# A change to a kernel

A Trainium2 kernel in raw Bass. Each change is traced through the code before it is run; then its result is given, and at the end why.

## The inputs

From the reference program:

~~~python
kernel_name = 'mk_hybrid_d1_jaxref_r8_f778f1'
~~~

The reference program's inputs, by name, type and shape:

~~~text
L0_attn_a_x: float32 [1, 1024, 256]
L0_attn_a_Win: float32 [12320, 256]
L0_attn_a_Wout: float32 [256, 2048]
L0_attn_a_A_log: float32 [32]
L0_attn_a_dt_bias: float32 [32]
L0_attn_a_conv_w_x: float32 [32, 64, 4]
L0_attn_a_conv_w_b: float32 [32, 128, 4]
L0_attn_a_conv_w_c: float32 [32, 128, 4]
L0_attn_b_in_proj_w: float32 [256, 1344]
L0_attn_b_conv_w: float32 [768, 4]
L0_attn_b_conv_b: float32 [768]
L0_attn_b_A_log: float32 [64]
L0_attn_b_D: float32 [64]
L0_attn_b_dt_bias: float32 [64]
L0_attn_b_norm_w: float32 [512]
L0_attn_b_out_proj_w: float32 [512, 256]
L0_ffn_wa: float32 [256, 16]
L0_ffn_rg: float32 [16, 256, 128]
L0_ffn_rgb: float32 [16, 128]
L0_ffn_rw1: float32 [16, 256, 128]
L0_ffn_rb1: float32 [16, 128]
L0_ffn_rw2: float32 [16, 128, 256]
L0_ffn_rb2: float32 [16, 256]
L0_ffn_sg: float32 [2, 256, 128]
L0_ffn_sgb: float32 [2, 128]
L0_ffn_sw1: float32 [2, 256, 128]
L0_ffn_sb1: float32 [2, 128]
L0_ffn_sw2: float32 [2, 128, 256]
L0_ffn_sb2: float32 [2, 256]
~~~

## The kernel

This version passes the check below. Parts that the changes do not touch are left out, as marked.

~~~python
from contextlib import ExitStack
import numpy as np
import concourse.bass as bass
from concourse import mybir
from concourse.alu_op_type import AluOpType as ALU
ACT = mybir.ActivationFunctionType
F32 = mybir.dt.float32
F32R = mybir.dt.float32r
F16 = mybir.dt.float16
BF16 = mybir.dt.bfloat16
I32 = mybir.dt.int32
AX_X = mybir.AxisListType.X
P = 128
T, D = 1024, 256
NC = T // P
KD = D // P
TAPS = 4
NS = 128
BANK = 512
# ... lines 20 to 23 left out
HB, PB = 64, 8
# ... lines 25 to 28 left out
SUB = P // 2
# ... lines 30 to 39 left out
E, F, SH = 16, 128, 2
# ... lines 41 to 43 left out
CHOICES = 2
LISTS = CHOICES * NC
BLOCKS = (CHOICES * T - E) // P + E
LISTED = BLOCKS + 1
PADS = 6
RING = 4
GROUPED = 4
DENSE = CHOICES * T // P
UPS = 8
SETTLED = E - 1
# ... lines 54 to 69 stand in the diff
    return ap[:, c * P:(c + 1) * P]
BUSY_NORM = ((12, 4, 4, 0), (5, 5, 5, 0), (45, 5, 5, 0), (5, 5, 5, 0))
BUSY_NARROW = (4, 2, 6, 2)
# ... lines 73 to 76 left out
    def wait_ge(self, sem, value):
        if value > self.reached.get(sem.name, 0):
            self.engine.wait_ge(sem, value)
            self.reached[sem.name] = value
# ... lines 81 to 156 left out
PLACE_FROM = {("ln", 2, 0): 0, "cumhT": 2}
def places():
    at, had, place, ahead = 0, {}, {}, {}
    for u in FILLED:
        at = PLACE_FROM.get(u, at) % 4
        place[u], ahead[u], had[at] = at, had.get(at), u
        at += 1
    return place, ahead
PLACE, AHEAD = places()
# ... lines 166 to 170 left out
TILE_E = [PAIRS * TILES_A, PAIRS * TILES_A + 2 * SH + 2 + 2 * XT]
# ... lines 172 to 176 left out
LIGHT_B = (1, 2, 3, 4, 5)
# ... lines 178 to 192 left out
    for base in TILE_E:
# ... lines 194 to 199 left out
    for row in ROWS:
# ... lines 201 to 207 left out
                   "hi3", "lo0", "lo1", "lo2", "lo"]}
DECAY_POOL = ["u", "um1", "err", "sum", "corr", "dt", "a", "floor", "quant", "hi", "lo", "dtl", "wd0", "wd", "dec",
              "elo2a", "elo2"]
# ... lines 211 to 217 stand in the diff
def n_decay(side, name):
    return (len(DECAY_DVE["a"]) if side == "b" else 0) + DECAY_DVE[side].index(name) + 1
def n_decay_pool(name):
# ... lines 221 to 223 left out
def n_router(n, name):
    return len(ROUTER) * n + ROUTER.index(name) + 1
PLACES = [(p, half) for half in range(2) for p in range(SH)]
STEPS = PLACES
# ... lines 228 to 234 stand in the diff
 wb0 cb nw dskip ci_st ci0 ci1 ci2 mv0 mv1 mv2
 const zero ln_stat ln_mean ln_eps ln_rstd ln_v ln_hi unit proj dve_done act_done hi split narrow
 tap0 tap term light silu z decay decay_act expo expo_sel expd ud state square sq_sum nrm normed decay_pool nar_zero ln_bias
 tables pads biasT biasT_s owned owned_s ringw0 ringw1 ringw2 ringw3 ringw4 ringw5 ringw6 ringw7 gelu hid down router res x_sh x_y x_out ranked marked listed
 blk_t blk_ht blk_up blk_gelu blk_hid blk_dn blk_y blk_o blk_r blk_w
 bconst cw_half fixed pad piece masked masked_p y_zero gated_hi gated_lo wo_hi wo_lo out_split heads ud_b st_half tile_y y_out squared gates rms x_b x_a x_s out_lo x_lo sq_acc sq""".split()
def hybrid_block(nc, io):
    with ExitStack() as ctx:
        def sb(name, shape, dtype=F32):
            return ctx.enter_context(nc.sbuf_tensor(name, shape, dtype))
        sem = Sems(nc, ctx, SEMS)
# ... lines 246 to 248 left out
        ident = sb("ident", [P, P])
        tri = sb("tri", [P, P])
        ones = sb("ones", [P, P])
        revidx = sb("revidx", [P, E])
        neghalf = sb("neghalf", [P, 2 * NC])
        wa_e = sb("wa_e", [P, KD, E])
        gb = sb("gb", [P, EXPERTS])
# ... lines 256 to 262 stand in the diff
        bn6 = sb("bn6", [P, NC, 6])
        bn2 = sb("bn2", [P, NC, 2])
        rstd = sb("rstd", [P, NC])
        eps_rstd = sb("eps_rstd", [P, NC])
        nbias = sb("nbias", [P, NC])
        bcast = [sb(f"bcast{i}", [P, T])[:, :] for i in range(4)]
        narrow_rows = bcast[3]
# ... lines 270 to 275 left out
        psum = ctx.enter_context(nc.psum_tensor("psum", [P, 8 * BANK], F32))
# ... lines 277 to 282 left out
        arena = sb("arena", [P, ARENA])
        def lay_out(**sizes):
            at, out = 0, {}
# ... lines 286 to 310 left out
        term_a = v[:, NC // 2:NC, :].rearrange("p c d -> p (c d)")
        def term_of(j, i):
# ... lines 313 to 319 stand in the diff
        assert EXPERTS * WORDS + KD * STRETCH + 2 * F + D + 2 * F == 18944
        w_e = G_["w"].rearrange("p (s n) -> p s n", s=EXPERTS)
        aff, key = (G_[n].rearrange("p (e c) -> p e c", c=NC) for n in ("aff", "key"))
        S_e = G_["S"].rearrange("p (e c) -> p e c", c=NC)
        one = G_["one"].rearrange("p (k e c) -> p k e c", k=CHOICES, c=NC)
# ... lines 325 to 332 stand in the diff
        token, result = G_["token"].bitcast(I32), G_["result"].bitcast(I32)
        counted, done_a, done_b = (G_[n].rearrange("p (i e) -> p i e", i=2) for n in ("nb", "pa", "pb"))
        gate_e = G_["yT"][:, STRETCH:STRETCH + 3 * BANK].rearrange("p (r t) -> p r t", r=3)
        hid_e = G_["yT"][:, STRETCH - 2 * BANK:STRETCH].rearrange("p (r t) -> p r t", r=2)
        bias_rows, b2_rows = G_["rows"][0:EXPERTS, 0:2 * F], G_["rows"][0:EXPERTS, 2 * F:2 * F + D]
        gathered = bcast[0].rearrange("p (r d) -> p r d", r=RING)
        given = bcast[1].rearrange("p (r d) -> p r d", r=RING)
        hT_e = G_["hT"].rearrange("p (k t) -> p k t", k=KD)
        yT_e = G_["yT"].rearrange("p (k t) -> p k t", k=KD)
        gate_b, hid_b = (G_[n].rearrange("p (r n) -> p r n", r=2) for n in ("gate_b", "hid_b"))
# ... lines 343 to 396 left out
        def bank_of(unit):
            at = 4 + PLACE[unit]
            return psum[:, at * BANK:(at + 1) * BANK]
# ... lines 400 to 406 stand in the diff
        turn_bank = psum[:, 7 * BANK:8 * BANK]
        ranks = rank_bank[:, 0:NC * E].rearrange("p (c e) -> p e c", e=E)
        counts = rank_bank[:, NC * E:(NC + 1) * E]
        def result_rows(k, q):
            at = k * T + 2 * q * P
            return scratch_y[at:at + 2 * P, :].rearrange("(c p) d -> p c d", c=2)
# ... lines 413 to 422 left out
        def sync_program(sp):
# ... lines 424 to 469 left out
            def load_experts(name, first, last):
                i = first - SH if first >= SH else E
                es = slice(i, i + last - first)
                for k in range(KD):
                    for g, up in enumerate(("wg", "wu")):
                        at = (2 * k + g) * F
                        load(name, w_e[:, first:last, at:at + F], io[up][es, :, k, :].rearrange("e p f -> p e f"))
                load(name, w_e[:, first:last, 2 * KD * F:WORDS], io["wd"][es].rearrange("e f d -> f e d"))
            def first_experts(n):
                if n == 0:
# ... lines 480 to 486 left out
                    on.wait_ge(sem["dve_done"], N_DVE["F", PAIRS - 1, 1])
# ... lines 488 to 494 left out
            def experts(n):
# ... lines 496 to 507 left out
                for r in range(RING):
                    on.wait_ge(sem[f"sct{r}"], 16 * n_given(n, DENSE - 1, r))
                for q in range(NC // 2):
                    load(f"yl{q}", y_e[:, 0, 2 * q:2 * q + 2, :], result_rows(0, q))
            def copy_weights(n):
                done = BLOCKS * n
                on.wait_ge(sem["router"], n_router(n, "at_w"))
# ... lines 515 to 523 left out
                        on.wait_ge(sem["blk_ht"], DENSE * n + j - RING + 1)
# ... lines 525 to 531 left out
                on.wait_ge(sem["down"], len(STEPS))
# ... lines 533 to 584 left out
        def tensor_program(pe):
# ... lines 586 to 605 left out
            def layer_norm(k, q):
                bank = open_bank(("ln", k, q))
                if k == 2:
                    on.wait_ge(sem["x_sh"], NC // 2)
                keep_busy(bank, BUSY_NORM[k][q])
                for c in (2 * q, 2 * q + 1):
                    on.wait_ge(sem["ln_v"], NC * k + c + 1)
                    on.wait_ge(sem["ident"], 16)
                    for i in range(KD):
                        at = (c % 2) * KD + i
# ... lines 616 to 624 left out
            def narrow_half(k, units, n, half):
# ... lines 626 to 630 left out
                for o, (q, (i, j)) in enumerate((q, p) for q in range(KD) for p in PRODUCTS):
                    at = (i * KD + q) * HB
# ... lines 633 to 669 left out
            def first_layer():
# ... lines 671 to 722 left out
                def project_out(units):
                    for unit in units:
# ... lines 725 to 729 left out
                        _, g, q, dh = unit
# ... lines 731 to 737 left out
                def last_split_out():
# ... lines 739 to 742 left out
                    for i in range(GROUP):
                        for c in range(NC):
                            for n, (iw, ih) in enumerate(PRODUCTS):
                                m = pe.matmul(psum[:, c * D:(c + 1) * D],
                                              gated_parts(i)[:, ih, c // 4, c % 4 * P:(c % 4 + 1) * P],
                                              split_down[:, i, iw], start=(i == 0 and c % 2 == 0 and n == 0), stop=False,
                                              skip_group_check=True)
                    m.then_inc(sem["out_split"], 1)
                def last_out(i):
                    j = PAIRS - GROUP + i
                    on.wait_ge(sem["dve_done"], N_DVE["F", j, 1])
# ... lines 754 to 803 left out
            def experts(n):
                k, first = 2 * n + 1, TILE_E[n]
                def up(s, parts=(0, 1)):
                    p, half = STEPS[s]
                    if s >= 2:
                        on.wait_ge(sem["hid"], len(STEPS) * n + s - 1)
                    elif n == 0:
                        on.wait_ge(sem["x_s"], 2 * s + 2)
                    else:
                        on.wait_ge(sem["y_out"], 2 * XT)
                        on.wait_ge(sem["rms"], 1)
                    for part in parts:
                        product(wide_of(s)[:, part * BANK:(part + 1) * BANK], first + 2 * p + part, half, k)
                def out_cols(c):
                    return psum[:, 4 * BANK + c * D:4 * BANK + (c + 1) * D]
                def down(s, chunks=range(NC // 2)):
                    p, half = STEPS[s]
                    on.wait_ge(sem["hid"], len(STEPS) * n + s + 1)
                    on.wait_ge(sem["act_done"], N_ACT["narT", n])
                    on.wait_ge(sem["dve_done"], N_DVE["nar1", n])
                    if half == 1:
                        on.wait_ge(sem["router"], n_router(n, "result"))
# ... lines 826 to 830 left out
                    if i == NC // 2 - 1:
                        m.then_inc(sem["down"], 1)
                def rank():
                    on.wait_ge(sem["tables"], N_TABLES)
                    on.wait_ge(sem["router"], n_router(n, "mask"))
                    for s in range(1, NC + 1):
                        at = (NC - s) * E
                        pe.matmul(rank_bank[:, 0:(NC + 1) * E], ones16[:, :], mask16[:, at:at + (NC + 1) * E],
                                  start=(s == 1), stop=False, skip_group_check=True)
                    pe.matmul(rank_bank[:, 0:NC * E], tri16[:, :], mask, start=False, stop=True,
                              skip_group_check=True).then_inc(sem["ranked"], 1)
# ... lines 842 to 851 stand in the diff
                    on.wait_ge(sem["ub"], 16)
                    for i, columns in enumerate((gb, ub)):
                        m = pe.transpose(turn_bank[0:EXPERTS, i * F:(i + 1) * F], columns[:, :], ident[:, :])
                    m.then_inc(sem["biasT"], 1)
                def own_biases():
                    on.wait_ge(sem["router"], n_router(n, "whose"))
                    on.wait_ge(sem["hid"], len(STEPS) * (n + 1))
                    on.wait_ge(sem["b2"], 16 * (n + 1))
                    for g in range(2):
                        pe.matmul(own_bank[:, g * LISTED:(g + 1) * LISTED], bias_rows[0:E, g * F:(g + 1) * F],
                                  whose[0:E, :], start=True, stop=True, skip_group_check=True)
                    for k2 in range(KD):
                        m = pe.matmul(own_bank[:, (2 + k2) * LISTED:(3 + k2) * LISTED], chunk(b2_rows, k2), whose,
                                      start=True, stop=True, skip_group_check=True)
                    m.then_inc(sem["owned"], 1)
                def turn_in(i):
# ... lines 868 to 876 stand in the diff
                    done = BLOCKS * n
                    slot_w, bank = ring_up[:, j % UPS, :], up_banks[j % 2]
                    on.wait_ge(sem[f"ringw{j % UPS}"], 16 * n_ringed(n, j))
                    on.wait_ge(sem["blk_ht"], DENSE * n + min(j + 1, DENSE))
                    on.wait_ge(sem["pads"], PADS * (n + 1))
                    if j >= 2:
                        on.wait_ge(sem["blk_hid"], done + j - 1)
                    for g in range(2):
                        for i in range(KD):
                            m = pe.matmul(bank[:, g * F:(g + 1) * F], slot_w[:, (2 * i + g) * F:(2 * i + g + 1) * F],
                                          hT_e[:, i, bass.ds(at, P)], start=(i == 0), stop=(i == KD - 1),
                                          skip_group_check=True)
                    m.then_inc(sem["blk_up"], 1)
                def block_down(j):
                    done = BLOCKS * n
                    slot_w = ring_down[:, j % RING, :]
# ... lines 893 to 902 stand in the diff
                    on.wait_ge(sem["blk_y"], BLOCKS * n + i + SETTLED + 1)
                    on.wait_ge(sem["x_sh"], NC // 2 * (n + 1))
                    on.wait_ge(sem["blk_r"], DENSE * n + i)
                    for dh in range(KD):
                        m = pe.transpose(row_bank[:, dh * P:(dh + 1) * P], yT_e[:, dh, i * P:(i + 1) * P], ident[:, :])
                    m.then_inc(sem["blk_o"], 1)
                head(E, k, narrow_units(n), 2 * n + 1, lambda: up(0))
                up(1)
                turn_biases()
                down(0)
# ... lines 913 to 921 stand in the diff
                for j in range(BLOCKS + 2):
                    if j < BLOCKS:
                        if j % GROUPED == 0:
                            at = block_values(at_s, mybir.EngineType.PE, j, 0, DENSE * P,
                                              "a place in the sorted rows, capped at their end")
# ... lines 927 to 941 stand in the diff
                    if n == BESIDE:
                        on.wait_ge(sem["dve_done"], N_DVE["ln", 2, 3])
                        on.wait_ge(sem["act_done"], N_ACT["dt1", "b"])
                    elif not before:
                        on.wait_ge(sem["blk_y"], BLOCKS)
                        on.wait_ge(sem["blk_r"], DENSE)
# ... lines 948 to 977 left out
                def add_states(c):
                    on.wait_ge(sem["ud_b"], c + 1)
                    on.wait_ge(sem["act_done"], N_ACT["Bs", 1])
                    for n in (2 * c, 2 * c + 1):
                        if n < STATES:
                            rs = slice(n % 2 * SUB, (n % 2 + 1) * SUB)
                            bank = open_bank(("add", n))
                            pe.matmul(bank, chunk(B["Bs"], c)[rs], ud_b[rs, c % 2, :], start=True, stop=True).then_inc(
# ... lines 986 to 1104 left out
        def scalar_program(act):
# ... lines 1106 to 1160 left out
            def first_layer():
# ... lines 1162 to 1218 left out
                def gated_hi(j):
                    on.wait_ge(sem["dve_done"], N_DVE["F", j, 1])
# ... lines 1221 to 1305 left out
            def expert_weights(n, p):
                first, slot = TILE_E[n], w_e[:, p]
# ... lines 1308 to 1311 left out
            def experts(n):
                k, first = 2 * n + 1, TILE_E[n]
                def gelu(s):
# ... lines 1315 to 1317 left out
                    if s >= 3:
                        on.wait_ge(sem["hid"], len(STEPS) * n + s - 2)
                    act.activation(gate_e[:, s % 3, :], wide_of(s)[:, 0:BANK], ACT.Gelu,
                                   bias=gb[:, E + p:E + p + 1]).then_inc(sem["gelu"], 1)
                def block_gelu(j):
                    done = BLOCKS * n
                    on.wait_ge(sem["blk_up"], done + j + 1)
                    if j >= 2:
                        on.wait_ge(sem["blk_hid"], done + j - 1)
                    act.activation(gate_b[:, j % 2, :], up_banks[j % 2][:, 0:F], ACT.Gelu,
# ... lines 1328 to 1335 stand in the diff
                    on.wait_ge(sem["biasT"], n + 1)
                    act.copy(bias_rows, turn_bank[0:EXPERTS, 0:2 * F]).then_inc(sem["biasT_s"], 1)
# ... lines 1338 to 1341 left out
                act.activation(aff, bank_of(unit)[:, 0:NC * E].rearrange("p (c e) -> p e c", c=NC), ACT.Exp,
# ... lines 1343 to 1348 left out
                act.copy(G_["own"], own_bank).then_inc(sem["owned_s"], 1)
                on.wait_ge(sem["owned_s"], n + 1)
                on.wait_ge(sem["router"], n_router(n, "at_s"))
                for j in range(BLOCKS + 1):
                    if j < BLOCKS:
                        block_gelu(j)
                    if j >= 1:
                        if (j - 1) % GROUPED == 0:
                            at = block_values(at_s, mybir.EngineType.Activation, j - 1, 0, DENSE * P,
                                              "a place in the sorted rows, capped at their end")
                        block_out(j - 1, at[(j - 1) % GROUPED])
                for r in range(RING):
                    on.wait_ge(sem[f"sct{r}"], 16 * n_given(n, DENSE - 1, r))
                for q in range(NC // 2):
                    act.dma_start(y_e[:, 1, 2 * q:2 * q + 2, :], result_rows(1, q)).then_inc(sem[f"yl{q}"], 16)
            def second_layer():
# ... lines 1365 to 1367 left out
                def first_tap(i):
# ... lines 1369 to 1375 left out
                    if i in LIGHT_B:
                        far, place = TAPS - 1, LIGHT_B.index(i)
                        if place >= TERMS_B:
                            on.wait_ge(sem["light"], n_light_b(LIGHT_B[place - TERMS_B]))
# ... lines 1380 to 1486 left out
        def vector_program(dve):
# ... lines 1488 to 1519 left out
            def add_out(units):
                for unit in units:
# ... lines 1522 to 1527 left out
                    _, g, q, dh = unit
# ... lines 1529 to 1603 left out
            def first_layer():
# ... lines 1605 to 1629 left out
                def mask(j, g, q):
# ... lines 1631 to 1739 left out
            def experts(n):
                k, first = 2 * n + 1, TILE_E[n]
                def hidden(s):
                    p, half = STEPS[s]
                    on.wait_ge(sem["proj"], n_proj(first + 2 * p + 1, half))
                    on.wait_ge(sem["gelu"], len(STEPS) * n + s + 1)
                    on.wait_ge(sem["ub"], 16)
                    if s >= 2:
                        on.wait_ge(sem["down"], len(STEPS) * n + s - 1)
# ... lines 1749 to 1755 left out
                def after(name):
                    on.wait_ge(sem["router"], n_router(n, name))
                def first_best(i, tag):
                    dve.tensor_reduce(best[:, i], by_chunk(aff), AX_X, ALU.min).then_inc(sem["router"], 1)
                    after("max" + tag)
                    dve.tensor_tensor(key, aff, over_e(best[:, i]), ALU.is_equal).then_inc(sem["router"], 1)
# ... lines 1762 to 1764 left out
                                      ALU.mult).then_inc(sem["router"], 1)
                    after("key" + tag)
                    dve.tensor_reduce(G_["km"], by_chunk(key), AX_X, ALU.max).then_inc(sem["router"], 1)
                    after("km" + tag)
                    dve.tensor_tensor(one[:, i], key, over_e(G_["km"]), ALU.is_equal).then_inc(sem["router"], 1)
                    after("one" + tag)
                def route_first():
                    on.wait_ge(sem["act_done"], N_ACT["narT", n])
                    dve.tensor_scalar(aff, aff, 1.0, FARTHEST, ALU.add, ALU.min).then_inc(sem["router"], 1)
# ... lines 1774 to 1776 left out
                                             op1=ALU.add).then_inc(sem["router"], 1)
# ... lines 1778 to 1782 left out
                                      ALU.add).then_inc(sem["router"], 1)
                def shares():
                    dve.reciprocal(G_["best"], G_["best"]).then_inc(sem["router"], 1)
                    after("each")
                    dve.tensor_tensor(G_["den"], best[:, 0], best[:, 1], ALU.add).then_inc(sem["router"], 1)
                    after("sum")
                    dve.reciprocal(G_["den"], G_["den"]).then_inc(sem["router"], 1)
                    after("share")
                    dve.tensor_tensor(share, best, G_["den"].unsqueeze(1).to_broadcast([P, CHOICES, NC]),
                                      ALU.mult).then_inc(sem["router"], 1)
                def places():
                    def at(ap, back=0):
                        return ap[:, :, 8 - back:8 - back + E]
                    on.wait_ge(sem["ranked"], n + 1)
                    dve.tensor_copy(counted[:, 1, 8:8 + E], counts).then_inc(sem["router"], 1)
                    dve.tensor_scalar(counted[:, 0, 8:8 + E], counts, P / 2 - 0.5, ROUND_P, ALU.add, ALU.add).then_inc(
                        sem["router"], 1)
                    after("up")
                    dve.tensor_scalar(counted[:, 0, 8:8 + E], counted[:, 0, 8:8 + E], ROUND_P, None,
                                      ALU.subtract).then_inc(sem["router"], 1)
                    after("count")
                    for src, dst, back in ((counted, done_a, 1), (done_a, done_b, 2), (done_b, done_a, 4),
                                           (done_a, done_b, 8)):
                        dve.tensor_tensor(at(dst), at(src), at(src, back), ALU.add).then_inc(sem["router"], 1)
                        after(f"by{back}" if back < 8 else "ends")
                    dve.scalar_tensor_tensor(out=G_["st"], in0=done_b[:, 1, 8:8 + E], scalar=-1.0,
                                             in1=counted[:, 1, 8:8 + E], op0=ALU.add,
                                             op1=ALU.subtract).then_inc(sem["router"], 1)
                    after("starts")
                    dve.tensor_tensor(S_e, ranks, spread(G_["st"], NC),
                                      ALU.add).then_inc(sem["router"], 1)
                    after("place")
                    dve.tensor_tensor(picked, one, S_e.unsqueeze(1).to_broadcast([P, CHOICES, E, NC]),
                                      ALU.mult).then_inc(sem["router"], 1)
                    after("picked")
# ... lines 1818 to 1838 stand in the diff
                        sem["router"], 1)
                    after("second")
                    dve.tensor_tensor(token, list_bank, G_["flag"], ALU.add).then_inc(sem["router"], 1)
                    dve.tensor_copy(result, list_bank).then_inc(sem["router"], 1)
# ... lines 1843 to 1846 left out
                def owners():
                    dve.tensor_tensor(before_b, spread(floors[0:E, :], E),
                                      done_b[0:E, 0, 8:8 + E].unsqueeze(1).to_broadcast([E, LISTED, E]),
                                      ALU.is_ge).then_inc(sem["router"], 1)
                    after("before")
                    dve.tensor_reduce(nth, before_b, AX_X, ALU.add).then_inc(sem["router"], 1)
                    after("nth")
                    dve.tensor_scalar(nth, nth, E - 1.0, None, ALU.min).then_inc(sem["router"], 1)
                    after("capped")
                    dve.tensor_scalar(at_w, nth[0:1, :], float(WORDS), float(ROUTED_FROM), ALU.mult, ALU.add).then_inc(
                        sem["router"], 1)
                    dve.tensor_scalar(whose[0:E, :], nth, lane[0:E, 0:1], None, ALU.is_equal).then_inc(sem["router"], 1)
                def skips():
                    dve.tensor_tensor(G_["spare"], counted[:, 0, 8:8 + E], counted[:, 1, 8:8 + E],
                                      ALU.subtract).then_inc(sem["router"], 1)
                    after("spare")
                    dve.tensor_tensor(before_b, before_b, G_["spare"][0:E, :].unsqueeze(1).to_broadcast([E, LISTED, E]),
                                      ALU.mult).then_inc(sem["router"], 1)
                    after("skipped")
                    dve.tensor_reduce(skipped, before_b, AX_X, ALU.add).then_inc(sem["router"], 1)
                    after("less")
                    dve.tensor_tensor(at_f, floors[0:E, :], skipped, ALU.subtract).then_inc(sem["router"], 1)
                    after("from")
# ... lines 1870 to 1876 stand in the diff
                    on.wait_ge(sem["blk_gelu"], done + j + 1)
                    on.wait_ge(sem["owned_s"], n + 1)
                    if j >= 2:
                        on.wait_ge(sem["blk_dn"], done + j - 1)
                    dve.scalar_tensor_tensor(out=hid_b[:, j % 2, :], in0=up_banks[j % 2][:, F:2 * F],
                                             scalar=owned[:, 1, j:j + 1], in1=gate_b[:, j % 2, :], op0=ALU.add,
                                             op1=ALU.mult).then_inc(sem["blk_hid"], 1)
                def weights_in(j, at):
                    if j >= RING:
                        on.wait_ge(sem["blk_dn"], BLOCKS * n + j - RING + 1)
                    dve.tensor_copy(ring_down[:, j % RING, :], down_e[:, bass.ds(at, D)]).then_inc(sem["blk_w"], 1)
                def rows_out(i):
                    on.wait_ge(sem["blk_o"], DENSE * n + i + 1)
                    if i >= RING:
                        on.wait_ge(sem[f"sct{i % RING}"], 16 * n_given(n, i - RING, i % RING))
# ... lines 1892 to 1902 stand in the diff
                narrowed()
                route_first()
# ... lines 1905 to 1907 left out
                hidden(2)
                tokens()
# ... lines 1910 to 1931 stand in the diff
                        shares()
                    if j in ADD_V_AT:
                        add_v(ADD_V_AT.index(j))
                    if j in ADD_SHARED_AT:
                        add_shared(ADD_SHARED_AT.index(j))
# ... lines 1937 to 1939 left out
                    for q in range(NC // 2):
                        add_experts(1, q)
            def add_experts(n, q):
# ... lines 1943 to 1948 stand in the diff
                            on.wait_ge(sem["x_y"], NC * n + c + 1)
                        dve.scalar_tensor_tensor(out=x[:, c, :], in0=y_e[:, i, c, :], scalar=share[:, i, c:c + 1],
                                                 in1=x[:, c, :], op0=ALU.mult, op1=ALU.add).then_inc(
# ... lines 1952 to 1956 left out
            def second_layer():
# ... lines 1958 to 1972 left out
                def second_piece(hl, name):
                    on.wait_ge(sem["piece"], hl + 1)
                    dve.tensor_tensor(pieces[:, :, hl, 1, :], bank_of(name).rearrange("p (q t) -> p q t", t=P),
                                      pieces[:, :, hl, 0, :].bitcast(F32), ALU.subtract).then_inc(sem["dve_done"], 1)
# ... lines 1977 to 2005 left out
                def mask(k):
                    for j in by_dve(k):
                        buf = expo_buf(k, j)
                        on.wait_ge(sem["act_done"], N_ACT["D", 4 * k + j])
# ... lines 2010 to 2109 left out
        def gpsimd_program(pool):
# ... lines 2111 to 2128 left out
            def select(r3, fill):
                return pool.affine_select(out=r3, in_=r3, compare_op=ALU.is_ge, fill=fill, base=0,
                                          pattern=[[0, NC], [1, P]], channel_multiplier=-1)
            def first_layer():
# ... lines 2133 to 2193 left out
                def softplus_out():
# ... lines 2195 to 2198 left out
                    pool.tensor_scalar(s["dec"], s["t2"], 1.0, None, ALU.subtract).then_inc(sem["decay_pool"], 1)
                    after("um1")
                    pool.tensor_tensor(s["t1"], s["dec"], s["t1"], ALU.subtract).then_inc(sem["decay_pool"], 1)
# ... lines 2202 to 2209 left out
                    pool.tensor_tensor(s["dt"], s["t0"], s["t1"], ALU.subtract).then_inc(sem["decay_pool"], 1)
                def log_decay():
# ... lines 2212 to 2223 left out
                    pool.tensor_scalar(s["hi"], s["t1"], QUANTUM, None, ALU.subtract).then_inc(sem["decay_pool"], 1)
                    after("hi")
                    pool.tensor_tensor(s["lo"], s["t0"], s["hi"], ALU.subtract).then_inc(sem["decay_pool"], 1)
                def factors():
# ... lines 2228 to 2231 left out
                    pool.tensor_tensor(s["wd"], s["tothi"], s["cumhi"], ALU.subtract).then_inc(sem["decay_pool"], 1)
# ... lines 2233 to 2291 left out
            def expert_weights(n, p):
                slot = w_e[:, p]
# ... lines 2294 to 2296 left out
            def experts(n):
                def clear_pads():
# ... lines 2299 to 2301 left out
                        pool.memset(ap[:, :, 0:8], 0.0).then_inc(sem["pads"], 1)
                    pool.memset(hT_e[:, :, DENSE * P:], 0.0).then_inc(sem["pads"], 1)
                    on.wait_ge(sem["unit"], N_FILLED["narT", n])
# ... lines 2305 to 2311 stand in the diff
                    pool.indirect_dma_start(gathered[:, i % RING, :], None, scratch_v,
                                            bass.IndirectOffsetOnAxis(token[:, i:i + 1], 0)).then_inc(
                                                sem[f"gth{i % RING}"], 16)
                def scatter(i):
                    on.wait_ge(sem["blk_r"], DENSE * n + i + 1)
                    pool.indirect_dma_start(scratch_y, bass.IndirectOffsetOnAxis(result[:, i:i + 1], 0),
                                            given[:, i % RING, :], None).then_inc(sem[f"sct{i % RING}"], 16)
# ... lines 2319 to 2326 left out
                on.wait_ge(sem["router"], n_router(n, "token"))
                for i in range(DENSE):
                    gather(i)
                on.wait_ge(sem["router"], n_router(n, "result"))
                for i in range(DENSE):
                    scatter(i)
            def fixed(part):
                done = [(0, 11, 5)[part]]
                def after():
                    done[0] += 1
                    on.wait_ge(sem["bconst"], done[0])
                def select(out, compare, fill, base, pattern, step):
                    pool.affine_select(out=out, in_=out, compare_op=compare, fill=fill, base=base, pattern=pattern,
                                       channel_multiplier=step).then_inc(sem["bconst"], 1)
# ... lines 2341 to 2366 left out
            def second_layer():
# ... lines 2368 to 2386 left out
                def mask(k):
                    for j in range(4):
                        if j not in by_dve(k):
                            buf = expo_buf(k, j)
                            on.wait_ge(sem["act_done"], N_ACT["D", 4 * k + j])
# ... lines 2392 to 2426 left out
            pool.memset(neghalf[:, :], -0.5).then_inc(sem["const"], 1)
            pool.memset(narrow_flat[:, :].bitcast(F32), 0.0).then_inc(sem["nar_zero"], 1)
# ... lines 2429 to 2435 stand in the diff
                          allow_small_or_imprecise_dtypes=True).then_inc(sem["tables"], 1)
            first_layer()
# ... lines 2438 to 2447 left out
def kernel(**inputs):
# ... lines 2449 to 2468 left out
    def up(routed, shared):
        return np.concatenate([routed, shared]).reshape(EXPERTS, KD, P, F).transpose(0, 2, 1, 3)
# ... lines 2471 to 2505 left out
~~~

## The check

Each version is built for the chip and then run in the instruction-level simulator with its race detector on. The run must end, and the outputs must be finite and agree with the reference within bounds. A version can fail by a data race, a semaphore race, a deadlock, NaN or inf, wrong values, a read of memory that it has not written, or a refusal by the build. The simulator fills memory that was never written with NaN and refuses most reads of bytes that still belong to an earlier tile. The race detector takes semaphore waits and drains, with what follows from them, as order. Queue order serves between TensorE's matmuls and transposes, except in the row-tile case below; on another engine it does not order a compute instruction's write after an earlier compute instruction's read, whatever the distance. It also counts as data races, when nothing orders them, two engines on one PSUM bank and 32-partition quadrant, reads included; two matmuls from different row tiles of one tiling mode into one bank and quadrant; and two Pool instructions in which different Q7 cores both read or both write the same 16 partitions, the cores being counted from each operand's start partition. A wait on an engine's compute instruction covers its earlier compute instructions. Most reads of SBUF or PSUM bytes last written under another tensor's name are refused, padding included.

## Change 1, to the kernel above

~~~diff
--- before.py
+++ after.py
@@ -54,16 +54,16 @@
 CONSTANTS_AT = (6, 8, 10, 13, 18)
 WORDS = 2 * KD * F + D
 ROUTED_FROM = SH * WORDS
-ROUND_P = 1.5 * 2.0 ** 30
+ROUND_P, ROUND_SUB = 1.5 * 2.0 ** 30, 1.5 * 2.0 ** 29
 FARTHEST = 1.6e38
 N_LOADS = (20, 30)
-N_TABLES = 6
+N_TABLES = 7
 DECAY_FLOOR = -105.0
 QUANTUM = 1.5 * 2.0 ** 13
 MASKED = -30000.0
 PRODUCTS = ((0, 0), (1, 0), (0, 1))
 def turned_after(j):
-    return [1] if j == 0 else [2, 3] if j == 1 else [j + 2] if j + 2 < DENSE else []
+    return [j + 2] if j + 2 < DENSE else []
 def spread(ap, n):
     return ap.unsqueeze(len(ap.shape)).to_broadcast([*ap.shape, n])
 def chunk(ap, c):
@@ -211,7 +211,7 @@
 DECAY_ACT = {"a": ["alog", "eexp", "ln", "elo", "eneg", "ehi", "wd", "dec"], "b": ["alog", "eexp", "ln", "inv"]}
 ROUTER = ["inc", "max1", "eq1", "key1", "km1", "one1", "aff2", "max2", "eq2", "key2", "km2", "one2", "mask"]
 ROUTER += ["members", "up", "count", "by1", "by2", "by4", "ends", "starts"]
-ROUTER += ["place", "picked", "slot", "high", "base", "mark", "row", "hot0", "hot1", "second", "token", "result"]
+ROUTER += ["place", "picked", "slot", "high", "base", "mark", "row", "hot", "second", "token", "result"]
 ROUTER += ["before", "nth", "capped", "at_w", "whose", "spare", "skipped", "less", "from", "at_s"]
 ROUTER += ["each", "sum", "share", "parts"]
 FIELDS = ("dt", "t1", "hi", "cumlo", "tothi", "totlo", "t0", "t2", "t3", "lo", "cumhi", "wd", "dec")
@@ -228,7 +228,7 @@
 STEP_OF = {place: s for s, place in enumerate(PLACES)}
 SHARES_AT = 3
 ADD_V_AT = (1, 2, 3, 4)
-ADD_SHARED_AT = (5, 6, 7, 8)
+ADD_SHARED_AT = (None, None, 7, 8)
 NARROW_AT = 12
 SEMS = """x0 x1 x2 x3 x4 x5 x6 x7 ident tri rev cw wdt dtb alog wa0 wa1 wo0 scratch
  row0 row1 row2 row3 wsh wrt wae gb ub b2 v_st yl0 yl1 yl2 yl3 gth0 gth1 gth2 gth3 sct0 sct1 sct2 sct3
@@ -256,7 +256,8 @@
         ub = sb("ub", [P, EXPERTS])
         tri16 = sb("tri16", [P, P], BF16)
         ones16 = sb("ones16", [P, P], BF16)
-        column = sb("column", [P, P], F16)
+        column = sb("column", [P, SUB], F16)
+        halves = sb("halves", [P, P // SUB * DENSE])
         person = sb("person", [P, LISTS])
         floors = sb("floors", [P, LISTED])
         lane = sb("lane", [P, 1])
@@ -313,7 +314,7 @@
             return y2 if (j, i) == (0, LIGHT[1]) else term_a
         STRETCH = DENSE * P + P
         G_ = lay_out(w=EXPERTS * WORDS, hT=KD * STRETCH, rows=2 * F + D, gate_b=2 * F, wout=XT * D, yT=KD * STRETCH,
-                     hid_b=2 * F, mark=LISTS * DENSE // 2, aff=NC * E, key=NC * E, one=CHOICES * NC * E, mask=NC * E,
+                     hid_b=2 * F, mark=LISTS * DENSE, aff=NC * E, key=NC * E, one=CHOICES * NC * E, mask=NC * E,
                      S=NC * E, own=4 * LISTED, best=LISTS, km=NC, den=NC, share=LISTS, slot=LISTS,
                      high=LISTS, base=LISTS, row=LISTS, nb=2 * (8 + E), pa=2 * (8 + E), pb=2 * (8 + E), st=E,
                      spare=E, token=DENSE, result=DENSE, flag=DENSE)
@@ -325,8 +326,8 @@
         picked = bcast[3][:, T - CHOICES * NC * E:T].rearrange("p (k e c) -> p k e c", k=CHOICES, c=NC)
         mask16 = G_["mask"].bitcast(BF16)
         mask = mask16[:, NC * E:2 * NC * E]
-        mark = G_["mark"].bitcast(F16).rearrange("p (i b) -> p i b", b=DENSE)
-        hot = bcast[2].bitcast(F16).rearrange("p (i r) -> p i r", r=P)
+        mark = G_["mark"].bitcast(F16).rearrange("p (i b) -> p i b", b=P // SUB * DENSE)
+        hot = bcast[2].bitcast(F16)[:, 0:LISTS * SUB].rearrange("p (i r) -> p i r", r=SUB)
         best = G_["best"].rearrange("p (k c) -> p k c", k=CHOICES)
         share = G_["share"].rearrange("p (k c) -> p k c", k=CHOICES)
         slot = G_["slot"].rearrange("p (k c) -> p k c", k=CHOICES)
@@ -400,7 +401,8 @@
         def wide_of(turn):
             return wide[turn % 2]
         up_banks = [psum[:, i * BANK:i * BANK + 2 * F] for i in (0, 3)]
-        out_bank, in_bank, row_bank = (psum[:, i * BANK:i * BANK + D] for i in (1, 2, 2))
+        out_banks, in_banks = ([psum[:, i * BANK:i * BANK + D] for i in pair] for pair in ((1, 5), (2, 4)))
+        row_bank = psum[:, 2 * BANK:2 * BANK + D]
         own_bank = psum[:, BANK:BANK + 4 * LISTED]
         rank_bank = psum[:, 6 * BANK:7 * BANK]
         list_bank = rank_bank[:, 2 * P:2 * P + DENSE]
@@ -842,10 +844,12 @@
                 def members():
                     on.wait_ge(sem["router"], n_router(n, "place"))
                     on.wait_ge(sem["marked"], n + 1)
-                    for i in range(LISTS):
-                        on.wait_ge(sem["router"], n_router(n, f"hot{i // NC}"))
-                        m = pe.matmul(list_bank, hot[:, i, :], mark[:, i, :], start=(i == 0), stop=(i == LISTS - 1),
-                                      skip_group_check=True)
+                    on.wait_ge(sem["router"], n_router(n, "hot"))
+                    for h in range(P // SUB):
+                        for i in range(LISTS):
+                            m = pe.matmul(list_bank[h * SUB:(h + 1) * SUB, :], hot[:, i, :],
+                                          mark[:, i, h * DENSE:(h + 1) * DENSE], start=(i == 0), stop=(i == LISTS - 1),
+                                          skip_group_check=True)
                     m.then_inc(sem["listed"], 1)
                 def turn_biases():
                     on.wait_ge(sem["gb"], 16)
@@ -868,9 +872,12 @@
                     done = DENSE * n
                     on.wait_ge(sem["hid"], len(STEPS) * (n + 1))
                     on.wait_ge(sem[f"gth{i % RING}"], 16 * n_given(n, i, i % RING))
-                    on.wait_ge(sem["blk_ht"], done + i)
+                    if i == 1:
+                        on.wait_ge(sem["x_sh"], NC // 2 * n + 1)
+                    if i >= 2:
+                        on.wait_ge(sem["blk_ht"], done + i - 1)
                     for k2 in range(KD):
-                        m = pe.transpose(in_bank[:, k2 * P:(k2 + 1) * P], gathered[:, i % RING, k2 * P:(k2 + 1) * P],
+                        m = pe.transpose(in_banks[i % 2][:, k2 * P:(k2 + 1) * P], gathered[:, i % RING, k2 * P:(k2 + 1) * P],
                                          ident[:, :])
                     m.then_inc(sem["blk_t"], 1)
                 def block_up(j, at):
@@ -893,10 +900,12 @@
                     on.wait_ge(sem["blk_w"], done + j + 1)
                     on.wait_ge(sem["blk_hid"], done + j + 1)
                     on.wait_ge(sem["owned_s"], n + 1)
-                    if j >= 1:
-                        on.wait_ge(sem["blk_y"], done + j)
+                    if j == 1:
+                        on.wait_ge(sem["x_sh"], NC // 2 * n + 2)
+                    if j >= 2:
+                        on.wait_ge(sem["blk_y"], done + j - 1)
                     for dh in range(KD):
-                        m = pe.matmul(out_bank[:, dh * P:(dh + 1) * P], slot_w[:, dh * P:(dh + 1) * P], hid_b[:, j % 2, :],
+                        m = pe.matmul(out_banks[j % 2][:, dh * P:(dh + 1) * P], slot_w[:, dh * P:(dh + 1) * P], hid_b[:, j % 2, :],
                                       start=True, stop=True, skip_group_check=True)
                     m.then_inc(sem["blk_dn"], 1)
                 def turn_out(i):
@@ -913,9 +922,8 @@
                 rank()
                 down(1)
                 up(2)
-                up(3, (0,))
                 members()
-                up(3, (1,))
+                up(3)
                 down(2)
                 own_biases()
                 on.wait_ge(sem["router"], n_router(n, "at_s"))
@@ -927,15 +935,16 @@
                         if j == 0:
                             turn_in(0)
                             down(3, (0, 1))
+                            turn_in(1)
                         block_up(j, at[j % GROUPED])
                     for i in turned_after(j):
                         turn_in(i)
                     if j < 2:
                         down(3, (2 + j,))
+                    if 1 <= j <= BLOCKS:
+                        block_down(j - 1)
                     if j >= SETTLED + 2:
                         turn_out(j - SETTLED - 2)
-                    if 1 <= j <= BLOCKS:
-                        block_down(j - 1)
             def second_layer():
                 def project(n, halves=(0, 1)):
                     before = [SEQ_B[m] for m in range(n) if WIDE_B[m] == WIDE_B[n]]
@@ -1328,8 +1337,10 @@
                                    bias=owned[:, 0, j:j + 1]).then_inc(sem["blk_gelu"], 1)
                 def block_out(j, at):
                     on.wait_ge(sem["blk_dn"], BLOCKS * n + j + 1)
+                    if j:
+                        on.wait_ge(sem["blk_y"], BLOCKS * n + j)
                     for k2 in range(KD):
-                        m = act.activation(yT_e[:, k2, bass.ds(at, P)], chunk(out_bank, k2), ACT.Identity,
+                        m = act.activation(yT_e[:, k2, bass.ds(at, P)], chunk(out_banks[j % 2], k2), ACT.Identity,
                                            bias=owned[:, 2 + k2, j:j + 1])
                     m.then_inc(sem["blk_y"], 1)
                 def biases_out():
@@ -1818,21 +1829,19 @@
                     dve.tensor_reduce(slot, picked.rearrange("p k e c -> p k c e"), AX_X, ALU.add).then_inc(
                         sem["router"], 1)
                     after("slot")
-                    dve.tensor_scalar(G_["high"], G_["slot"], 0.5 - P / 2, ROUND_P, ALU.add, ALU.add).then_inc(
+                    dve.tensor_scalar(G_["high"], G_["slot"], 0.5 - SUB / 2, ROUND_SUB, ALU.add, ALU.add).then_inc(
                         sem["router"], 1)
                     after("high")
-                    dve.tensor_scalar(G_["base"], G_["high"], ROUND_P, None, ALU.subtract).then_inc(sem["router"], 1)
+                    dve.tensor_scalar(G_["base"], G_["high"], ROUND_SUB, None, ALU.subtract).then_inc(sem["router"], 1)
                     after("base")
                     on.wait_ge(sem["tables"], N_TABLES)
-                    dve.tensor_tensor(mark, spread(G_["base"], DENSE),
-                                      floors[:, 0:DENSE].unsqueeze(1).to_broadcast([P, LISTS, DENSE]),
+                    dve.tensor_tensor(mark, spread(G_["base"], P // SUB * DENSE),
+                                      halves[:, :].unsqueeze(1).to_broadcast([P, LISTS, P // SUB * DENSE]),
                                       ALU.is_equal).then_inc(sem["router"], 1)
                     dve.tensor_tensor(G_["row"], G_["slot"], G_["base"], ALU.subtract).then_inc(sem["router"], 1)
                     after("row")
-                    for i in range(LISTS):
-                        m = dve.tensor_scalar(hot[:, i, :], column[:, :], G_["row"][:, i:i + 1], None, ALU.is_equal)
-                        if i % NC == NC - 1:
-                            m.then_inc(sem["router"], 1)
+                    dve.tensor_tensor(hot, spread(G_["row"], SUB), column[:, :].unsqueeze(1).to_broadcast([P, LISTS, SUB]),
+                                      ALU.is_equal).then_inc(sem["router"], 1)
                 def tokens():
                     on.wait_ge(sem["listed"], n + 1)
                     dve.tensor_scalar(G_["flag"], list_bank, float(T), -1.0 * T, ALU.is_ge, ALU.mult).then_inc(
@@ -1870,7 +1879,7 @@
                     dve.tensor_scalar(at_s, at_f[0:1, :], float(DENSE * P), None, ALU.min).then_inc(sem["router"], 1)
                 def block_in(i):
                     on.wait_ge(sem["blk_t"], DENSE * n + i + 1)
-                    dve.tensor_copy(hT_e[:, :, i * P:(i + 1) * P], in_bank.rearrange("p (k t) -> p k t", k=KD)).then_inc(
+                    dve.tensor_copy(hT_e[:, :, i * P:(i + 1) * P], in_banks[i % 2].rearrange("p (k t) -> p k t", k=KD)).then_inc(
                         sem["blk_ht"], 1)
                 def block_hidden(j):
                     done = BLOCKS * n
@@ -1892,11 +1901,14 @@
                     dve.tensor_copy(given[:, i % RING, :], row_bank).then_inc(sem["blk_r"], 1)
                 def add_v(q):
                     cs = slice(2 * q, 2 * q + 2)
+                    if q < 2:
+                        on.wait_ge(sem["x_sh"], NC // 2 * n + q + 1)
                     dve.tensor_tensor(x[:, cs, :], x[:, cs, :], v[:, cs, :], ALU.add).then_inc(sem["res"], 1)
                 def add_shared(q):
                     cs = slice(2 * q, 2 * q + 2)
-                    on.wait_ge(sem["down"], len(STEPS) * (n + 1))
-                    on.wait_ge(sem["res"], NC // 2 * n + q + 1)
+                    on.wait_ge(sem["down"], len(STEPS) * n + (2 if q < 2 else len(STEPS)))
+                    if q >= 2:
+                        on.wait_ge(sem["res"], NC // 2 * n + q + 1)
                     dve.tensor_tensor(x[:, cs, :], psum[:, 4 * BANK + 2 * q * D:4 * BANK + (2 * q + 2) * D].rearrange(
                         "p (c d) -> p c d", c=2), x[:, cs, :], ALU.add).then_inc(sem["x_sh"], 1)
                 hidden(0)
@@ -1910,22 +1922,23 @@
                 owners()
                 hidden(3)
                 skips()
+                add_shared(0)
                 on.wait_ge(sem["ln_v"], NC * (2 * n + 2))
                 on.wait_ge(sem["wrt"], 16 * N_LOADS[n])
                 after("at_w")
-                block_in(0)
                 for j in range(BLOCKS + 2):
-                    if j == 0:
-                        block_in(1)
                     if j < BLOCKS:
                         if j % GROUPED == 0:
                             at = block_values(at_w, mybir.EngineType.DVE, j, ROUTED_FROM, ROUTED_FROM + (E - 1) * WORDS,
                                               "a count of experts, capped at the last one")
                         weights_in(j, at[j % GROUPED])
-                        block_hidden(j)
-                    if j >= 1:
+                        if j == 0:
+                            block_in(0)
+                            add_shared(1)
+                            block_in(1)
                         for i in turned_after(j):
                             block_in(i)
+                        block_hidden(j)
                     if j >= SETTLED + 2:
                         rows_out(j - SETTLED - 2)
                     if j == SHARES_AT:
@@ -1943,6 +1956,7 @@
                 on.wait_ge(sem[f"yl{q}"], 16 * CHOICES * (n + 1))
                 on.wait_ge(sem["router"], n_router(n, "parts"))
                 on.wait_ge(sem["x_sh"], NC // 2 * n + q + 1)
+                on.wait_ge(sem["res"], NC // 2 * n + q + 1)
                 for i in range(CHOICES):
                     for c in (2 * q, 2 * q + 1):
                         if i:
@@ -2305,7 +2319,7 @@
                     pool.memset(whose, 1.0).then_inc(sem["pads"], 1)
                 def marks():
                     on.wait_ge(sem["router"], n_router(n, "mark"))
-                    pool.tensor_tensor(mark, mark, spread(person[:, :], DENSE), ALU.mult).then_inc(sem["marked"], 1)
+                    pool.tensor_tensor(mark, mark, spread(person[:, :], P // SUB * DENSE), ALU.mult).then_inc(sem["marked"], 1)
                 def gather(i):
                     if i >= RING:
                         on.wait_ge(sem["blk_t"], DENSE * n + i - RING + 1)
@@ -2429,7 +2443,8 @@
             for g in range(2):
                 pool.memset(st_a[:, g, 0, :], 0.0).then_inc(sem["zero"], 1)
             pool.memset(ones16[:, :], 1.0).then_inc(sem["tables"], 1)
-            for table, pattern, base, step in ((column, [[1, P]], 0, 0), (person, [[P, LISTS]], 0, 1),
+            for table, pattern, base, step in ((column, [[1, SUB]], 0, 0), (person, [[P, LISTS]], 0, 1),
+                                               (halves, [[SUB, P // SUB], [P, DENSE]], 0, 0),
                                                (lane, [[1, 1]], 0, 1),
                                                (floors, [[P, LISTED]], 0, 0)):
                 pool.iota(table[:, :], pattern=pattern, base=base, channel_multiplier=step,
~~~

### Trace

1. Hunks in order.
 - Constants: `ROUND_SUB` is new; `N_TABLES` goes 6 to 7; `turned_after(j)` becomes `[j + 2]`.
 - `ROUTER`: `hot0, hot1` become one `hot`. `ADD_SHARED_AT` becomes `(None, None, 7, 8)`.
 - SBUF: `column` becomes [P, 64] F16, `halves` [P, 32] is new, `mark` doubles in the arena, and `hot` is the first 1024 F16 of `bcast[2]`.
 - PSUM: `out_banks` (1, 5), `in_banks` (2, 4), `row_bank` 2.
 - PE: `members` in two halves; `turn_in` and `block_down` double-banked with `x_sh` waits; `up(3)` whole after `members`; `turn_in(1)` moved into j == 0; `block_down` before `turn_out`.
 - ACT: `block_out` waits `blk_y`.
 - DVE: places in 64s, `hot` as one instruction, `add_shared(0)` and `(1)` early, `add_v` waits on `x_sh`, loop reordered, `add_experts` waits on `res`.
 - Pool: `marks` width, the `halves` iota.

2. Numbers: DENSE 16, LISTS 16, BLOCKS 2032 // 128 + 16 = 31, SETTLED 15, STEPS 4.

3. Rounding. 1.5·2^29 lies between 2^29 and 2^30, where the fp32 spacing is 64. Slot 0..63 minus 31.5 gives -31.5..31.5, which rounds to 0; slot 64 gives 32.5, which rounds to 64. So `base` is a multiple of 64 and `row` is 0..63.

4. Tables. `halves` at h*16+b holds 64h + 128b from `[[SUB, P // SUB], [P, DENSE]]`, 32 values for 32 columns. Whether the builder takes a two-level pattern on a two-dimensional output is not printed; the element counts agree. Tables increments: the iota tuple grows from four to five, so 6 to 7 matches. DVE waits `tables` 7 before reading `halves`; `column` is covered by that same wait. `person` reaches 2047, exact in F16.

5. Sizes. `mark` needs 16·32 F16 = 256 words = LISTS*DENSE. `hot` uses 1024 of the 2048 F16 in `bcast[2]`. `column` loses 128 bytes and `halves` adds 128. The arena layout grows by 512 bytes; `ARENA` is left out, so its room cannot be summed. The asserted 18944 covers regions ahead of `mark` and is unchanged.

6. `members`. Is the split accumulation sound? For h = 0 the 16 matmuls write partitions 0-63 and for h = 1 partitions 64-127, columns 256-271 of bank 6. The Trainium skill's PSUM page states that a first matmul clears bits only over the bank and the quadrants it writes, so h = 1's start leaves quadrants 0 and 1 alone, and h = 0 is already complete. Contraction is over all 128 partitions, so no different row tiles arise. Entry (h·64+row, b) receives the person of slot 128b+64h+row, as before. The rank columns in bank 6 lose only bits; `hot` follows DVE's reads of `ranks`.

7. `router` counts: one name removed and one increment removed (two marked loop instructions to one). `members` waits `hot`. The `hot` instruction has [P,16,64] on all three operands, in SBUF, and follows `after("row")`. Both inputs start at partition 0.

8. Does `up(3)` after `members` stall? `members` needs `hot` and `marked`, from DVE and Pool. `hidden(2)`, ahead of `tokens`, needs `up(2)`, issued before `members`. Nothing printed ahead of `hot` needs `up(3)`; DVE lines 1905-1907 are left out.

9. Bank 4. `out_cols(0..1)` are bank 4, and `add_shared(0)` reads exactly 4*BANK..4*BANK+512. It waits `down` 4n+2, so both half-0 products are finished. `turn_in(1)` waits `x_sh` 4n+1 and so cannot overwrite the sum early. `turn_in(2)` waits `blk_ht` 1 (block 0 copied from bank 2), `turn_in(3)` waits 2, and `turn_in(15)` waits 14: each covers the copy two back.

10. Bank 5. `add_shared(1)` reads it; `block_down(1)` waits `x_sh` 4n+2. `block_down(2)` waits `blk_y` 1, `block_down(30)` waits 29: the previous reader of that bank is `block_out(j-2)`. Bank 1's first write, j = 0, is behind `owned_s`, the copy of `own_bank`.

11. Overlapping writes of `yT_e`. Successive blocks may overlap at `at`, and PE no longer serialises every `block_out`. The added ACT wait `blk_y` ≥ j closes that. `hid_e` lies in `yT`: `down(3, (3,))` is still issued before `block_down(0)`, on which `block_out(0)` waits.

12. Loop, first trips. PE j = 0: `turn_in(0)`, part of `down(3)`, `turn_in(1)`, `block_up(0)` on `blk_ht` 1, `turn_in(2)`. DVE j = 0: `weights_in(0)`, `block_in(0)`, `add_shared(1)` on `down` 2 already issued, `block_in(1)`, `block_in(2)`, `block_hidden(0)`. `block_in(2)` needs `turn_in(2)`, which needs `block_in(0)` and a `block_up(0)` that needs no hidden row. No cycle.

13. Middle trip j = 8. PE's `block_up(8)` needs `blk_hid` 7 and `turn_in(10)` needs `blk_ht` 9. DVE's `block_in(10)` precedes `block_hidden(8)`, and both values come from earlier DVE trips. `weights_in(8)` needs `blk_dn` 5, issued at PE trip 5. It advances.

14. End. At j = 17, `block_down(16)` needs `blk_hid` 17 (DVE trip 16), then `turn_out(0)` needs `blk_y` 16. `row_bank` shares bank 2 with even `turn_in`s; `block_up(15)` has waited `blk_ht` 16, so all copies are over. `turn_out(15)` waits `blk_y` 31, so bank 5's last read precedes any later PE write, `layer_norm(2)` in bank 4 included.

15. `x`. `add_shared(0)` now writes x chunks 0-1 before DVE's own `ln_v` wait. Could the normalising reader of x still run? PE's transposes wait `ln_v` for those chunks, and the half-0 projections and `down` follow them; `down` 4n+2 therefore carries that order. `add_v(0)` and `(1)` wait `x_sh` 4n+1 and 4n+2; `add_shared(2)` and `(3)` wait `res` 4n+3 and 4n+4 at trips 7 and 8, after `add_v` at 3 and 4. `ADD_SHARED_AT.index(7)` is 2. `x_sh` rises in q order; `add_experts` now waits on both sums; for q < 2 `add_v` is the later writer.

16. Second use, n = 1. `turn_in(0)` drops its `blk_ht` wait, but `hid` 8 covers the wide bank's readers; `x_sh` targets become 5 and 6, reachable in order.

17. Weighing. No fault follows from printed lines. The riskiest new access is `turn_in(1)` into bank 4 over shared-expert sums, closed by `on.wait_ge(sem["x_sh"], NC // 2 * n + 1)`. What remains open is the unseen arena limit and the two-level iota pattern. The forecast is a pass.

Verdict before the run: it passes the check (chance of passing: 85 in 100).

### Result

The version passed the check. It also gave the right result on a Trainium2 chip.

## Why change 1 passed

A near version failed with a data race:

~~~text
RaceCondition: Single-core race (core 0)
WRITE(arena) without proper synchronization with prior op WRITE(arena) which is Activation instruction #567, but this WRITE is only synchronized with Activation instructions through #566.
Prior Instruction I-10046 : ACT Activation out=[dt.float32@arena_set:R[Activation_tmp_10044][[31456, 128], [1, 128]]] in=[dt.float32@psum_set+512:[[4096, 128], [1, 128]], dt.float32@arena_set+25664:[[31456, 128], [1, 1]], 1, 0] func=ActivationFunctionType.Identity 
[cut]
~~~

From that version to this one:

~~~diff
--- before.py
+++ after.py
@@ -1338,4 +1338,6 @@
                 def block_out(j, at):
                     on.wait_ge(sem["blk_dn"], BLOCKS * n + j + 1)
+                    if j:
+                        on.wait_ge(sem["blk_y"], BLOCKS * n + j)
                     for k2 in range(KD):
                         m = act.activation(yT_e[:, k2, bass.ds(at, P)], chunk(out_banks[j % 2], k2), ACT.Identity,
~~~

The place most easily broken is the order of Activation's own writes to `yT_e`. Each `block_out` writes 128 columns starting at the runtime offset `at`, and `at_s` is the block floor less the skipped rows, so a later expert's block can start inside the unused tail of an earlier one. The rows come out right only if the later block lands last.

In the earlier kernel the single `out_bank` supplied that order. `block_down(j)` waited `blk_y` at `done + j`, and `block_out(j)` waited for that matmul's `blk_dn`. With two banks, `block_down(j)` waits only `done + j - 1`, which leaves `block_out(j - 1)` uncovered. The added `on.wait_ge(sem["blk_y"], BLOCKS * n + j)` restores it.

The near version lacks just that wait. Its message names prior Activation #567 as a write that reads PSUM at offset 512, bank 1, so the first half of an even block's output. The later write was covered only through #566, likely the `block_gelu` of the next block, which the loop issues just ahead of that `block_out` and whose completion reaches the later write through `blk_gelu`, `blk_hid` and `blk_dn`. The later write is cut from the message; it is likely the next block's `block_out`. The deciding rule comes from the check: on engines other than TensorE, order comes from semaphore waits and drains, not the queue. Whether the near version would go wrong on a chip was not run.

The trace in hindsight. The forecast was right. Step 11 decided it: successive blocks may overlap in `yT_e`, PE no longer serialises every `block_out`, and the added `blk_y` wait closes that. The closing step instead named `turn_in(1)` into bank 4 as the riskiest access; that one is closed too, by its `x_sh` wait. Steps 4 and 5 left the two-level iota pattern and the arena's room open; the accepted build and the passing check settle both. Steps 8 and 16 rested partly on left-out lines: the DVE calls ahead of `tokens()`, and the layout of the wide banks.

To carry over. When a single PSUM output bank becomes two, check whether the old reuse wait also ordered the evacuating engine's writes to overlapping destinations; if it did, another wait from which the earlier write's completion follows, or an explicit drain of that engine, has to take its place.
